# A change to a kernel

A Trainium2 kernel in raw Bass. Each change is traced through the code before it is run; then its result is given, and at the end why.

## The inputs

From the reference program:

~~~python
kernel_name = 'mk_audio_tower_d2_tok_audfeat768_r4_dc8526'
~~~

The reference program's inputs, by name, type and shape:

~~~text
x: float32 [16, 750, 192]
L0_tok_gamma: float32 [192]
L0_tok_beta: float32 [192]
L0_tok_w: float32 [192]
L0_tok_b: float32 [1]
L0_attn_log_lambda: float32 [192, 16]
L0_attn_Wd: float32 [192, 192]
L0_attn_bd: float32 [192]
L0_attn_WB: float32 [16, 192]
L0_attn_WC: float32 [16, 192]
L0_attn_Wout: float32 [192, 3072]
L0_attn_bout: float32 [192]
L0_ffn_gate_w: float32 [192, 16]
L0_ffn_gate_b: float32 [16]
L0_ffn_bias: float32 [16]
L0_ffn_Wu: float32 [16, 192, 128]
L0_ffn_bu: float32 [16, 128]
L0_ffn_Wg: float32 [16, 192, 128]
L0_ffn_bg: float32 [16, 128]
L0_ffn_Wd: float32 [16, 128, 192]
L0_ffn_bd: float32 [16, 192]
L0_ffn_sWu: float32 [192, 128]
L0_ffn_sbu: float32 [128]
L0_ffn_sWg: float32 [192, 128]
L0_ffn_sbg: float32 [128]
L0_ffn_sWd: float32 [128, 192]
L0_ffn_sbd: float32 [192]
L1_attn_w_qkv: float32 [576, 192]
L1_attn_b_qkv: float32 [576]
L1_attn_w_proj: float32 [192, 192]
L1_attn_b_proj: float32 [192]
L1_ffn_ln_w: float32 [192]
L1_ffn_w_router: float32 [192, 16]
L1_ffn_wi: float32 [16, 192, 768]
L1_ffn_wo: float32 [16, 768, 192]
~~~

## The kernel

This version passes the check below. Parts that the changes do not touch are left out, as marked.

~~~python
from contextlib import ExitStack
import concourse.bass as bass
from concourse import mybir
F32 = mybir.dt.float32
BF16 = mybir.dt.bfloat16
F32R = mybir.dt.float32r
I32 = mybir.dt.int32
U32 = mybir.dt.uint32
ALU = mybir.AluOpType
ACT = mybir.ActivationFunctionType
AX = mybir.AxisListType.X
NB, N_IN, D = 16, 750, 192
S = 525
T = NB * S
TP, TT = 105, 5
DS = D + 2
OFF = 512 - (S + 1) // 2
CUT = ((0, 512 - OFF), (512 - OFF, S))
KC, KT = 96, 2
def semaphores(nc, ctx, prefix):
    mine = []
    def sem(name):
        mine.append(nc.alloc_semaphore(prefix + name))
        return mine[-1]
# ... lines 25 to 30 left out
    def __init__(self, eng, sem, per=0, turn=0):
        self.eng, self.sem, self.base, self.n, self.per = eng, sem, turn * per, 0, per
# ... lines 33 to 39 left out
    def wait(self, back=0):
# ... lines 41 to 52 left out
NS, NU, NA = 16, 24, 128
NH = D - NA
def scan_constants(nc, ctx):
    sb = lambda name, shape, dt=F32: ctx.enter_context(nc.sbuf_tensor("ab_" + name, shape, dt))
    return {
        "ident": sb("ident", [128, 128]), "wdT": sb("wdT", [KC, KT, 256]), "wbcT": sb("wbcT", [KC, KT, 128]),
        "woutT": sb("woutT", [128, NU, D]), "nlam": sb("nlam", [128, NU]), "bdc": sb("bdc", [128, 2]),
        "bo": sb("bo", [TP, D]), "sel": sb("sel", [96, NU, 128], BF16),
    }
def token_selection(nc, x, gamma, beta, w, b0, score_d, h0, loglam, wd, bd, wb, wc, wout, bout, W):
    P, G = 125, N_IN // 125
    NP, RP, RS = NB // 2, 4, 2
    PER_S, PER_R = 3 + RSQRT_STEPS + 4, 3
    with ExitStack() as ctx:
        sb = lambda name, shape, dt=F32: ctx.enter_context(nc.sbuf_tensor("a_" + name, shape, dt))
        sem = semaphores(nc, ctx, "a_")
        xt = sb("xt", [P, 2 * RP, G, DS])
        prod = sb("prod", [P, 2, G * D])
        gam, bet, wr, bb = sb("gam", [P, D]), sb("bet", [P, D]), sb("wr", [P, D]), sb("bb", [P, 1])
# ... lines 72 to 80 left out
        both, over, place, base = sb("both", [P, G]), sb("over", [P, G]), sb("place", [P, G]), sb("base", [P, 1])
# ... lines 82 to 93 left out
        wd_n, wout_n = sb("wd_n", [KC, 2, D]), sb("wout_n", [KC, 2, D * NS])
        wb_n, wc_n = sb("wb_n", [NS, D]), sb("wc_n", [NS, D])
        w_hi = sb("w_hi", [KC, 2, NS // 2, 128])
        ll, la = sb("ll", [128, NU]), sb("la", [128, NU])
        pW = ctx.enter_context(nc.psum_tensor("a_pW", [128, 2, 512], F32))
        s_w, s_id0, s_id, s_wT, s_wTc, s_lam = (sem(n) for n in ("s_w", "s_id0", "s_id", "s_wT", "s_wTc", "s_lam"))
        NW = 1 + 2 + NU
        block = ctx.enter_context(nc.Block())
        @block.sync
        def _(sp):
            def weights():
# ... lines 105 to 108 left out
                sp.dma_start(ll[:, 0:NS], loglam[0:NA, :]).then_inc(s_w, 16)
                two = loglam[NA:D, :].rearrange("e (j t) -> t e j", t=2)
                for t in range(2):
                    sp.dma_start(ll[64 * t:64 * t + 64, NS:NU], two[t], allow_slow_non_contiguous=True).then_inc(s_w, 16)
                    sp.dma_start(W["bdc"][64 * t:64 * t + 64, 1:2], bd[NA:D].rearrange("(e a) -> e a", a=1)).then_inc(s_w, 16)
                sp.dma_start(W["bdc"][:, 0:1], bd[0:NA].rearrange("(e a) -> e a", a=1)).then_inc(s_w, 16)
                sp.dma_start(W["bo"][:, :], bout.rearrange("(a d) -> a d", a=1).broadcast_to([TP, D])).then_inc(s_w, 16)
# ... lines 116 to 123 left out
            for dst, src in ((gam, gamma), (bet, beta), (wr, w)):
                sp.dma_start(dst[:, :], src.rearrange("(a d) -> a d", a=1).broadcast_to([P, D])).then_inc(s_const, 16)
            sp.dma_start(bb[:, :], b0.rearrange("(a d) -> a d", a=1).broadcast_to([P, 1])).then_inc(s_const, 16)
            for m in range(1, RP - 1):
                rows(m)
            for m in range(NP):
# ... lines 130 to 136 left out
                sp.dma_start(srow[:, mine, :].rearrange("p q n -> p (q n)"),
                             score_d[2 * m:2 * m + 2].rearrange("(a q) n -> a (q n)", a=1).broadcast_to([P, 2 * N_IN]))\
# ... lines 139 to 141 left out
                elif m + RP - 2 < NP:
                    rows(m + RP - 2)
        @block.scalar
        def _(act):
# ... lines 146 to 159 left out
            def turned(n):
                act.wait_ge(s_wT, n + 1)
                if n == 0:
                    act.activation(W["wdT"][:, :, 0:D], pW[0:KC, 0, 0:2 * D].rearrange("p (c d) -> p c d", c=KT), ACT.Copy)
                    ins = act.activation(W["wdT"][:, :, D:256],
                                         pW[0:KC, 0, 0:2 * D].rearrange("p (c d) -> p c d", c=KT)[:, :, NA:D], ACT.Copy)
                elif n < 3:
                    c = n - 1
                    for g in range(3):
                        act.activation(W["wbcT"][:, c, 32 * g:32 * g + NS], pW[0:KC, n % 2, 0:NS], ACT.Copy)
                    ins = act.activation(W["wbcT"][:, c, 96:96 + NS], pW[0:KC, n % 2, NS:2 * NS], ACT.Copy)
                else:
                    ins = act.activation(W["woutT"][:, n - 3, :], pW[:, n % 2, 0:D], ACT.Copy)
# ... lines 173 to 194 left out
        def _(pool):
# ... lines 196 to 199 left out
            ident, sel = W["ident"], W["sel"]
            pool.memset(ident[:, :], 0.0).then_inc(s_id0, 1)
            pool.memset(sel[:, :, :], 0.0).then_inc(s_id0, 1)
            pool.memset(W["wbcT"][:, :, :], 0.0).then_inc(s_id0, 1)
# ... lines 204 to 206 left out
            for g in range(3):
                pool.wait_ge(s_id, 1 + 2 * g)
                m = sel[32 * g:32 * g + 32, 0:NS, :]
                pool.affine_select(out=m, in_=m, compare_op=ALU.not_equal, fill=1.0, base=0,
                                   pattern=[[-1, NS], [0, 128]], channel_multiplier=1).then_inc(s_id, 1)
                pool.wait_ge(s_id, 2 + 2 * g)
                m = sel[32 * g:32 * g + 32, NS:NU, :].rearrange("p j (t e) -> p j t e", t=2)
                pool.affine_select(out=m, in_=m, compare_op=ALU.not_equal, fill=1.0, base=0,
                                   pattern=[[-2, NS // 2], [-1, 2], [0, NH]], channel_multiplier=1).then_inc(s_id, 1)
            pool.wait_ge(s_w, 16 * 11)
            for r in range(2):
                pool.wait_ge(s_id, 7 + r)
                pool.tensor_copy(w_hi[:, r, :, :].rearrange("p j (t e) -> p (j t) e", t=2),
                                 wout_n[:, r, :].rearrange("p (d n) -> p n d", n=NS)[:, :, NA:D]).then_inc(s_id, 1)
            last_row = pool.to_reg(T - 1)
            for b in range(NB):
                slot = b % (2 * RP)
                pool.wait_ge(s_dest, b + 1)
                for g in range(G):
                    pool.indirect_dma_start(h0, bass.IndirectOffsetOnAxis(ap=dest[:, slot, g:g + 1], axis=0),
# ... lines 227 to 231 left out
        def _(pe):
            pe.wait_ge(s_id, 9)
            pe.wait_ge(s_w, 16 * 11)
            ident = W["ident"]
            w4 = wout_n[:, :, :].rearrange("p c (d n) -> p c n d", n=NS)
            for n in range(NW):
# ... lines 238 to 245 left out
                elif n < 3:
                    c = n - 1
                    pe.transpose(bank[0:KC, 0:NS], wb_n[:, c * KC:(c + 1) * KC], ident[0:NS, 0:NS])
                    ins = pe.transpose(bank[0:KC, NS:2 * NS], wc_n[:, c * KC:(c + 1) * KC], ident[0:NS, 0:NS])
                else:
                    u = n - 3
                    for r in range(2):
                        rows = w4[:, r, u, 0:NA] if u < NS else w_hi[:, r, u - NS, :]
# ... lines 254 to 256 left out
        def _(dve):
# ... lines 258 to 264 left out
            pre.after(v.tensor_tensor(cst[:, :], cst[:, :], bb[:, :], ALU.add))
            pre.after(v.memset(base[:, :], 0.5 * N_IN))
            def scores(m):
# ... lines 268 to 274 left out
                v.tensor_tensor(prod[:, :, :].rearrange("p q (g d) -> p (q g) d", g=G), x3,
                                gw[:, :].rearrange("p (a d) -> p a d", a=1).broadcast_to([P, 2 * G, D]), ALU.mult)\
# ... lines 277 to 330 left out
            v.scalar_tensor_tensor(W["nlam"][:, :], ll[:, :], -1.0, la[:, :], ALU.mult, ALU.subtract)
def at(turn, per, n):
    return turn * per + (CREDIT + n)
# ... lines 334 to 349 left out
def ssm(nc, h0, W, ct_d, h1, load_later):
    H0W, H1W = 263, S - 263
    HALF = [(0, H0W), (H0W, S)]
    RING = 4
    LAG = 2
    FS = 9
    GU, NG = 4, NU // 4
    FRONT_AT = {2 * s + 1: s for s in range(FS)}
    ACT_LAG, DVE_LAG = 4, 3
# ... lines 359 to 364 stand in the diff
        ps = lambda name, shape: ctx.enter_context(nc.psum_tensor("b_" + name, shape, F32))
        sem = semaphores(nc, ctx, "b_")
        ident, wdT, wbcT, woutT = W["ident"], W["wdT"], W["wbcT"], W["woutT"]
        nlam, bdc, bo, sel = W["nlam"], W["bdc"], W["bo"], W["sel"]
        h = sb("h", [TP, 2, TT, DS])
        hb = sb("hb", [TP, 2, TT, D])
        ho = sb("ho", [TP, 2, TT, D])
        xn = sb("xn", [TP, TT, D])
        xT = sb("xT", [KC, KT, S])
        za, zr, zl = sb("za", [128, 2, H0W]), sb("zr", [128, 2, H0W]), sb("zl", [128, 2, H0W])
        delta = sb("delta", [128, 2, 2, S])
        bs = sb("bs", [96, 2, S], BF16)
# ... lines 377 to 382 stand in the diff
        pA = ps("pA", [TP, 3, 512])
# ... lines 384 to 389 stand in the diff
        s = {n: sem("q_" + n) for n in names}
        s_aa = sem("s_aa")
        block = ctx.enter_context(nc.Block())
        v, a = nc.vector, nc.scalar
        def batches(eng, body):
            for k in range(2):
                body(k, 0, k, k == 0, False)
# ... lines 397 to 402 left out
        def _(sp):
            rows = lambda x, b: x[bass.ds(b * S, S), :].rearrange("(t p) d -> p t d", p=TP)
            for k in range(2):
                sp.dma_start(h[:, k, :, :], rows(h0, k)).then_inc(s_h[k], 16)
            def body(b, i, k, first, last, load):
                sp.wait_ge(s_ct[k], i * 32 + 32)
                for g in range(NG):
                    if not load and g in LATER_AT[k]:
                        load_later(sp, LATER_AT[k][g])
# ... lines 412 to 426 stand in the diff
                        sp.wait_ge(s["xn"], at(b, 1, 1))
                        sp.wait_ge(s["hb"], at(b, 1, 1))
                        sp.dma_start(h[:, k, :, :], rows(h0, b + 2)).then_inc(s_h[k], 16)
            def store(b, k):
                sp.wait_ge(s["fin"], at(b, 3, 3))
                sp.dma_start(rows(h1, b), ho[:, k, :, :]).then_inc(s_out[k], 16)
            for k in range(2):
# ... lines 434 to 442 left out
        def cb_count(g):
            return sum(16 if q * GU < NS else 32 for q in range(g % 3, g + 1, 3))
        CB_ALL = [cb_count(3 + q) for q in range(3)]
        @block.gpsimd
        def _(pool):
            for n in ("ys", "hb", "delta", "fin"):
                pool.sem_inc(s[n], CREDIT)
            def biased(b, i, k, c):
# ... lines 451 to 454 left out
                ins = pool.tensor_tensor(hb[:, k, 2 * c:2 * c + n, :], h[:, k, 2 * c:2 * c + n, 0:D],
                                         bo[:, :].rearrange("p (a d) -> p a d", a=1).broadcast_to([TP, n, D]), ALU.add)
                if c == 2:
                    ins.then_inc(s["hb"], 1)
            def step_width(b, k, step):
                q, half = (step - 3) // 2, (step - 3) % 2
                lo, hi = HALF[half]
                pool.wait_ge(s["ln"], at(b, 4, step - 2))
                pool.tensor_tensor(delta[:, k, q, lo:hi], zr[:, half, 0:hi - lo], zl[:, half, 0:hi - lo], ALU.add)\
                    .then_inc(s["delta"], 1)
# ... lines 465 to 470 left out
            def body(b, i, k, first, last):
                for u in range(NU):
                    g = u // GU
                    if u % GU == 0:
                        pool.wait_ge(s_cb[g % 3], b * CB_ALL[g % 3] + cb_count(g))
                    pool.wait_ge(s["hs"], at(b, NU, u + 1))
                    pool.wait_ge(s["wo"], at(b, NU, u + 1 - RING))
                    pool.tensor_tensor(ys[:, u % RING, :], hs[:, u % RING, :], cb[:, g % 3, u % GU, :],
# ... lines 479 to 481 left out
                    if not last and 3 <= FRONT_AT.get(u - DVE_LAG, FS) < 7:
# ... lines 483 to 492 left out
        def front_act(b, i, k, step, ln_ready=None):
            n = b * 1
            a_eng = nc.scalar
            a_eng.wait_ge(s["front"], at(b, FS, step + 1))
            if step < 3:
                if step == 1:
                    dst = xT[:, :, 4 * TP:S]
                    src = pF[0:KC, 0:2 * TP].rearrange("p (c l) -> p c l", c=2)
                else:
                    dst, src = xT[:, step // 2, 0:4 * TP], pF[0:KC, 0:4 * TP]
                a_eng.activation(dst, src, ACT.Copy).then_inc(s["faR"], 1)
            elif step < 7:
                q, half = (step - 3) // 2, (step - 3) % 2
                w = HALF[half][1] - HALF[half][0]
                if step == 3:
                    a_eng.wait_ge(s["delta"], at(b, 4, 0))
                else:
                    a_eng.wait_ge(s["delta"], at(b, 4, step - 4))
                a_eng.activation(za[:, half, 0:w], pF[:, 0:w], ACT.Abs, bias=bdc[:, q:q + 1]).then_inc(s_aa, 1)
                a_eng.activation(zr[:, half, 0:w], pF[:, 0:w], ACT.Relu, bias=bdc[:, q:q + 1]).then_inc(s["faR"], 1)
                base = b * 8 + 2 * (step - 3)
                a_eng.wait_ge(s_aa, base + 1)
                a_eng.activation(za[:, half, 0:w], za[:, half, 0:w], ACT.Exp, scale=-1.0).then_inc(s_aa, 1)
                a_eng.wait_ge(s_aa, base + 2)
                a_eng.activation(zl[:, half, 0:w], za[:, half, 0:w], ACT.Ln, bias=1.0).then_inc(s["ln"], 1)
            else:
# ... lines 519 to 529 stand in the diff
                half = step - 7
                lo, hi = HALF[half]
                a_eng = nc.scalar
                a_eng.wait_ge(s["bR"], at(b, 2, half + 1))
# ... lines 534 to 540 stand in the diff
            for t in range(TT):
                ins = nc.scalar.activation(xn[:, t, :], h[:, k, t, 0:D], ACT.Identity, bias=h[:, k, t, D + 1:D + 2],
                                           scale=h[:, k, t, D:D + 1])
            ins.then_inc(s["xn"], 1)
        def out_act(b, i, k):
            a_eng = nc.scalar
            a_eng.wait_ge(s["wo"], at(b, NU, NU))
            a_eng.wait_ge(s_out[k], i * 16)
            for c in range(3):
                n = 2 if c < 2 else 1
                a_eng.activation(ho[:, k, 2 * c:2 * c + n, :], pA[:, c, 0:n * D].rearrange("p (t d) -> p t d", t=n),
                                 ACT.Copy).then_inc(s["ev"], 1)
        @block.scalar
        def _(act):
            for n in ("faR", "b1", "b2", "ln", "ae", "xn", "ev"):
# ... lines 556 to 558 left out
            for step in range(FS):
                front_act(0, 0, 0, step)
                front_act_late(0, 0, 0, step)
            def body(b, i, k, first, last):
                for u in range(NU):
                    q = 0 if u < NS else 1
                    if u == 0:
                        act.wait_ge(s["delta"], at(b, 4, 4))
                    act.wait_ge(s["hs"], at(b, NU, u + 1 - RING))
                    act.activation(ae[:, u % RING, :], delta[:, k, q, :], ACT.Exp, scale=nlam[:, u:u + 1])\
                        .then_inc(s["ae"], 1)
# ... lines 570 to 581 left out
        def front_pe(b, i, k, step):
# ... lines 583 to 585 left out
            pe.wait_ge(s["faR"], at(b, FS, step))
            if step < 3:
# ... lines 588 to 591 left out
                for c, t, col in tiles:
                    ins = pe.transpose(pF[0:KC, col:col + TP], xn[:, t, c * KC:(c + 1) * KC], ident[0:TP, 0:TP])
            else:
                if step == 8:
                    pe.wait_ge(s["bR"], at(b, 2, 1))
                half = (step - 3) % 2
                lo, hi = HALF[half]
                for c in range(KT):
                    lhs = wdT[:, c, 128 * ((step - 3) // 2):][:, 0:128] if step < 7 else wbcT[:, c, :]
                    ins = pe.matmul(pF[:, 0:hi - lo], lhs, xT[:, c, lo:hi], start=(c == 0), stop=(c == KT - 1))
            ins.then_inc(s["front"], 1)
        @block.tensor
        def _(pe):
            for n in ("front", "B", "wo"):
                pe.sem_inc(s[n], CREDIT)
            for step in range(FS):
                front_pe(0, 0, 0, step)
# ... lines 609 to 615 stand in the diff
            def project(b, u):
                pe.wait_ge(s["ys"], at(b, NU, u + 1))
                for t in range(TT):
                    if u == 0 and t % 2 == 0:
                        pe.wait_ge(s["ev"], at(b, 3, t // 2 - 2))
                    into = pA[:, t // 2, (t % 2) * D:(t % 2 + 1) * D]
                    ins = pe.matmul(into, ys[:, u % RING, t * TP:(t + 1) * TP], woutT[:, u % NU, :],
                                    start=(u == 0 and t % 2 == 0), stop=(u % NU == NU - 1), skip_group_check=True)
                ins.then_inc(s["wo"], 1)
            for u in range(2):
# ... lines 626 to 634 stand in the diff
                    if u in FRONT_AT and not last:
                        front_pe(b + 1, i + k, 1 - k, FRONT_AT[u])
            batches(pe, body)
            for u in range(NU - LAG, NU):
                project(NB - 1, u)
        def front_dve(b, i, k, step):
            dve = nc.vector
# ... lines 642 to 648 stand in the diff
            dve = nc.vector
            if step >= 7:
                half = step - 7
                lo, hi = HALF[half]
                dve.wait_ge(s["b2"], at(b, 2, half + 1))
                v.tensor_tensor(bs[64:96, k, lo:hi], br[64:96, 0:hi - lo], b2[64:96, 0:hi - lo],
                                ALU.subtract)\
                    .then_inc(s["bs"], 1)
                dve.wait_ge(s["bs"], at(b, 2, half + 1))
        @block.vector
        def _(dve):
            for n in ("bR", "bs", "bm", "hs"):
                dve.sem_inc(s[n], CREDIT)
# ... lines 662 to 680 stand in the diff
                            front_dve_late(b + 1, i + k, 1 - k, FRONT_AT[u - DVE_LAG - 1])
                        if FRONT_AT.get(u - 2, 0) >= 7:
                            front_dve(b + 1, i + k, 1 - k, FRONT_AT[u - 2])
            batches(dve, body)
def dense_loads(nc, keep, wu, wg, swu, swg):
    E, HID, KA, KB = 16, 128, 128, D - 128
    EA = E + 1
    spare = keep.enter_context(nc.sbuf_tensor("cw_spare", [128, 13 * 4 * TP + EA * D], F32))
    raw = [spare[:, n * EA * HID:(n + 1) * EA * HID].rearrange("p (e n) -> p e n", e=EA) for n in range(4)]
    sem = semaphores(nc, keep, "cw_")
    s_raw = [sem(f"s_raw{n}") for n in range(5)]
    early = {"spare": spare, "raw": raw, "s_raw": s_raw}
    def load(sp, part):
# ... lines 694 to 700 left out
    early["load"] = load
    return early
def dense_experts(nc, early, keep, h1, gate_w, gate_b, bias, wu, bu, wg, bg, wd, bd, swu, sbu, swg, sbg, swd, sbd, wt_d, h2,
# ... lines 704 to 715 left out
    FS = 5
# ... lines 717 to 722 left out
    s_raw = early["s_raw"]
# ... lines 724 to 726 left out
    spare = early["spare"]
    wb = spare[:, 0:EA * N].rearrange("p (e n) -> p e n", e=EA)
    raws = [early["raw"][0], early["raw"][1], early["raw"][2], early["raw"][3],
            spare[:, GROUPS[3][0] * N:GROUPS[3][0] * N + EA * D].rearrange("p (e n) -> p e n", e=EA)]
    with keep, ExitStack() as ctx:
        sb = lambda name, shape, dt=F32: ctx.enter_context(nc.sbuf_tensor("c_" + name, shape, dt))
        ps = lambda name, shape: ctx.enter_context(nc.psum_tensor("c_" + name, shape, F32))
        sem = semaphores(nc, ctx, "c_")
# ... lines 735 to 761 left out
        pDQ, pF = ps("pD", [128, 3, 512]), ps("pF", [128, 512])
# ... lines 763 to 785 left out
        bank = lambda c, pair: (2 * c + pair) % 3
# ... lines 787 to 792 left out
        def _(sp):
            row = lambda x: x.rearrange("(a d) -> a d", a=1)
            for c in range(2):
                sp.dma_start(h[:, c, :, :], tiles(h1, c)).then_inc(s_h[c], 16)
# ... lines 797 to 800 left out
            sp.dma_start(gb_s[:, :], row(gate_b).broadcast_to([TP, E])).then_inc(s_w, 16)
            sp.dma_start(bi_s[:, :], row(bias).broadcast_to([TP, E])).then_inc(s_w, 16)
# ... lines 803 to 807 left out
            def weights(c, groups):
# ... lines 809 to 812 left out
                for g in groups:
                    lo, hi = GROUPS[g]
                    sp.wait_ge(s["ac"], at(c, EA, hi - EA))
                    src = wt_d[c, lo:hi, :].rearrange("(a e) n -> a (e n)", a=1)
                    sp.dma_start(wb[:, lo:hi, :].rearrange("p e n -> p (e n)"),
                                 src.broadcast_to([HID, (hi - lo) * N])).then_inc(s_wb[g], 16)
# ... lines 819 to 825 left out
            def body(c, i, k, last):
# ... lines 827 to 830 left out
                sp.dma_start(y[:, c % YR, :, :], tiles(h1, c)).then_inc(s_y[c % YR], 16)
# ... lines 832 to 836 left out
            def rows(c):
                if c < NC:
                    sp.wait_ge(s["xn1"], at(c - 2, 1, 1))
                    sp.dma_start(h[:, c % 2, :, :], tiles(h1, c)).then_inc(s_h[c % 2], 16)
            sp.dma_start(K["bv"][:, :], row(b_qkv[2 * D:3 * D]).broadcast_to([TP, D])).then_inc(s_bq, 16)
            sp.wait_ge(s_k0, 6)
            for j in range(4):
                src = b_qkv[0:2 * D].rearrange("(g j d) -> j d g", j=4, d=HD)[j]
                sp.dma_start(K["bqk"][HP * j:HP * j + HD, :], src, allow_slow_non_contiguous=True).then_inc(s_bq, 16)
# ... lines 846 to 917 left out
        def front_pe(c, i, k, step):
            pe = nc.tensor
            if step < 2:
# ... lines 921 to 925 left out
                for t in range(CT):
                    ins = pe.transpose(pF[:, t * TP:(t + 1) * TP], xn[:, t, step * KA:(step + 1) * KA],
                                       ident[0:TP, 0:TP])
            elif step == 2:
                pe.wait_ge(s["xT"], at(c, 2, 2))
                for t in range(CT):
                    for cc in range(KT):
                        ins = pe.matmul(pF[0:TP, t * E:(t + 1) * E], xT[:, k, cc, t * TP:(t + 1) * TP],
                                        gw_s[:, cc, :], start=(cc == 0), stop=(cc == KT - 1))
            elif step == 3:
                pe.wait_ge(s["w"], at(c, 1, 1))
                for t in range(CT):
                    ins = pe.transpose(pF[0:EA, t * TP:(t + 1) * TP], w[:, k, t, :], ident[0:TP, 0:TP])
# ... lines 939 to 947 left out
        def _(pe):
# ... lines 949 to 954 left out
            for step in range(2, FS - 1):
                front_pe(0, 0, 0, step)
            pe.wait_ge(s["wT"], at(0, 1, 1))
            for n in range(2):
                ins = pe.transpose(pF[:, n * EA:(n + 1) * EA], bn[:, n, :], ident[0:EA, 0:EA])
# ... lines 960 to 999 left out
            def body(c, i, k, last):
                for e in range(EA):
                    if e < EA - 1:
                        up_gate(c, k, e + 1)
                    elif last < 2:
                        up_gate(c + 1, 1 - k, 0)
                    if e == 1:
                        front_pe(c, i, k, FS - 1)
                    if e > 0:
                        down(c, k, e - 1)
                    elif c > 0:
# ... lines 1011 to 1016 left out
        def front_act(c, i, k, step):
            act = nc.scalar
            if step in (0, 1):
                act.wait_ge(s["front"], at(c, FS, step + 1))
                act.activation(xT[:, k, step, :], pF[:, 0:N], ACT.Copy).then_inc(s["xT"], 1)
            elif step == 3:
                act.wait_ge(s["front"], at(c, FS, 4))
                act.activation(wT[:, :], pF[0:EA, 0:N], ACT.Copy).then_inc(s["wT"], 1)
        def x_high(c, k):
# ... lines 1026 to 1028 left out
            act.activation(xp[HI][:, k, :, :], xT[:, k, :, :], ACT.Copy).then_inc(s["xh"], 1)
        def normalise(c, k, t):
            act = nc.scalar
            if t == 0:
                act.wait_ge(s["stat"], at(c, 1, 1))
                act.wait_ge(s["front"], at(c, FS, -3))
            ins = act.activation(xn[:, t, 0:D], h[:, k, t, :], ACT.Identity, bias=nb_[:, t:t + 1], scale=rs[:, t:t + 1])
            if t == CT - 1:
                ins.then_inc(s["xn1"], 1)
                act.wait_ge(s["xn1"], at(c, 1, 1))
                act.activation(xn[:, :, D:2 * KA], xn[:, :, KA:D], ACT.Copy).then_inc(s["xn"], 1)
# ... lines 1040 to 1054 left out
        def _(act):
            for n in ("xn1", "xn", "xT", "wT", "su", "exp", "xh", "hi", "zn"):
                act.sem_inc(s[n], CREDIT)
            def high_part(n):
                act.wait_ge(s_raw[n], 64 if n in (2, 3) else 32)
                act.activation(highs[n][:, :, :], raws[n][:, :, :], ACT.Copy).then_inc(s_hi, 1)
# ... lines 1061 to 1071 left out
            act.activation(bc[:, :, :], pF[:, 0:2 * EA].rearrange("p (n e) -> p n e", n=2), ACT.Copy)\
# ... lines 1073 to 1076 left out
            def body(c, i, k, last):
                for e in range(EA):
# ... lines 1079 to 1084 left out
                    act.activation(ap[HI][:, r, :], ac[:, r, :], ACT.Copy).then_inc(s["hi"], 1)
# ... lines 1086 to 1100 left out
        def statistics(c, i, k, part, st):
# ... lines 1102 to 1109 left out
            elif part == 1:
# ... lines 1111 to 1117 left out
            elif part == 2:
# ... lines 1119 to 1124 left out
        def result_statistics(c, part, st):
# ... lines 1126 to 1132 left out
            elif part == 1:
# ... lines 1134 to 1140 left out
            elif part == 2:
# ... lines 1142 to 1156 left out
        def ranks(st, x, n, steps=range(5)):
            shape = [TP, CT, n, n]
            mine = x.rearrange("p t (e a) -> p t e a", a=1).broadcast_to(shape)
            theirs = x.rearrange("p t (a f) -> p t a f", a=1).broadcast_to(shape)
            a, b = c1[:, :, 0:n, 0:n], c2[:, :, 0:n, 0:n]
            tr = tri[:, 0:n, 0:n].rearrange("p (a e) f -> p a e f", a=1).broadcast_to(shape)
            for step in steps:
                if step == 0:
                    st.after(v.tensor_tensor(a, theirs, mine, ALU.is_gt))
                elif step == 1:
                    st.after(v.tensor_tensor(b, theirs, mine, ALU.is_equal))
                elif step == 2:
                    st.after(v.tensor_tensor(b, b, tr, ALU.mult))
                elif step == 3:
# ... lines 1171 to 1173 left out
        def route(c, k, part, st):
            dve = nc.vector
            wide = lambda x, n=E: x[:, :].rearrange("p (t a) -> p t a", a=1).broadcast_to([TP, CT, n])
            flat = lambda x: x[:, :].rearrange("p (a e) -> p a e", a=1).broadcast_to([TP, CT, E])
            if part == 0:
                dve.wait_ge(s["front"], at(c, FS, 3))
                st.after(v.tensor_tensor(lg[:, :, :], pF[0:TP, 0:CT * E].rearrange("p (t e) -> p t e", t=CT),
# ... lines 1181 to 1183 left out
            elif part == 1:
# ... lines 1185 to 1191 left out
            elif part < 4:
                ranks(st, gs[:, :, :], G, range(2) if part == 2 else range(2, 5))
            elif part == 4:
                st.after(v.tensor_scalar(gm[:, :, :], rk[:, :, 0:G], 3.5, -3.0e38, ALU.is_gt, ALU.mult))
                pair = sm[:, :, :].rearrange("p t (g a) -> p t g a", a=2)
                st.after(v.tensor_tensor(pair, pair, gm[:, :, :].rearrange("p t (g a) -> p t g a", a=1)
                                         .broadcast_to([TP, CT, G, 2]), ALU.add))
            elif part < 10:
                ranks(st, sm[:, :, :], E, (part - 5,))
            else:
                st.after(v.tensor_scalar(rk[:, :, :], rk[:, :, :], 3.5, 2.5, ALU.is_lt, ALU.mult))
                dve.wait_ge(s["front"], at(c, FS, -FS - 1))
# ... lines 1204 to 1214 left out
        def _(dve):
# ... lines 1216 to 1272 left out
            def body(c, i, k, last):
                st = Steps(dve, s_ro, RP, c + 1)
                sv = Steps(dve, s_va, VP, c + 2)
                for e in range(EA):
                    if e < EA - 1:
                        hidden(c, k, e + 1)
                    elif last < 2:
# ... lines 1280 to 1310 left out
NHD, HD, HG = 12, 16, 3
# ... lines 1312 to 1315 left out
def attention_inputs(nc, xn_d, qk_d, vq_d, K):
    v = nc.vector
    with ExitStack() as both:
        xT = both.enter_context(nc.sbuf_tensor("ef_xT", [KC, NB, KT, S], BF16))
        vb = both.enter_context(nc.sbuf_tensor("ef_vb", [TP, NB, TT, D], F32))
        with ExitStack() as ctx:
            sb = lambda name, shape, dt=F32: ctx.enter_context(nc.sbuf_tensor("e_" + name, shape, dt))
            sem = semaphores(nc, ctx, "e_")
            ps = lambda name, shape, dt=F32: ctx.enter_context(nc.psum_tensor("e_" + name, shape, dt))
# ... lines 1325 to 1336 left out
            def _(sp):
                def load(b, i, k):
# ... lines 1339 to 1342 left out
                for k in range(2):
                    load(k, 0, k)
                def turn(b, i, k, last):
                    if b + 2 < NB:
                        load(b + 2, i + 1, k)
# ... lines 1348 to 1354 left out
            def _(pe):
# ... lines 1356 to 1366 left out
                def body(b, i, k, last):
                    pe.wait_ge(s["xT"], at(b, 1, 1))
                    for r in range(3):
# ... lines 1370 to 1372 left out
                        for lo, hi in CUT:
                            for c in range(KT):
                                ins = pe.matmul(pQ[:, r, OFF + lo:OFF + hi], K["wcT"][:, c, r * 128:(r + 1) * 128],
# ... lines 1376 to 1389 left out
            def _(act):
                for n in ("xT", "y"):
                    act.sem_inc(s[n], CREDIT)
                def columns(b, i, k):
                    act.wait_ge(s["tr"], at(b, 1, 1))
                    for c in range(KT):
                        ins = nc.scalar.activation(
                            xT[:, b, c, :].rearrange("p (t l) -> p t l", t=TT),
                            pT[:, c, 0:TT * (TP + 1)].rearrange("p (t l) -> p t l", t=TT)[:, :, 0:TP], ACT.Copy)
                    ins.then_inc(s["xT"], 1)
                columns(0, 0, 0)
                def body(b, i, k, last):
                    for r in range(3):
                        act.wait_ge(s["qk"], at(b, 3, r + 1))
                        act.wait_ge(s["max"], at(b, 3, r - 2))
                        nc.scalar.activation(y[:, r, :], pQ[:, r, OFF:OFF + S], ACT.Identity,
# ... lines 1406 to 1465 left out
                st0.after(v.scalar_tensor_tensor(K["cs"][:, :], K["sc"][:, 3:4], HD ** -0.5, K["sc"][:, 4:5],
                                                 ALU.mult, ALU.mult))
                st0.after(v.reciprocal(K["csi"][:, :], K["cs"][:, :]))
        with ExitStack() as ctx:
            sb = lambda name, shape, dt=F32: ctx.enter_context(nc.sbuf_tensor("f_" + name, shape, dt))
            sem = semaphores(nc, ctx, "f_")
            ps = lambda name, shape, dt=F32: ctx.enter_context(nc.psum_tensor("f_" + name, shape, dt))
# ... lines 1473 to 1545 left out
    sb = lambda name, shape, dt=F32: ctx.enter_context(nc.sbuf_tensor("k_" + name, shape, dt))
# ... lines 1547 to 1556 left out
QM, QR = 512, S - 512
NT = 17
ST = 20
def heads_apart(pool, sem, mask, n=1):
# ... lines 1561 to 1574 left out
def attention_heads(nc, scratch, K, O, wi_r, wo_r):
# ... lines 1576 to 1578 left out
    with ExitStack() as ctx:
        sb = lambda name, shape, dt=F32: ctx.enter_context(nc.sbuf_tensor("g_" + name, shape, dt))
        sem = semaphores(nc, ctx, "g_")
        RING, NQ = 4, HG * NT
# ... lines 1583 to 1600 left out
        def _(sp):
            def load(b, i, k):
# ... lines 1603 to 1649 left out
                    pool.tensor_tensor(stt[:, k, 0, c:c + 1], raw[:, k, c:c + 1], K["cs"][:, 0:1],
                                       ALU.mult).then_inc(s["mn"], 1)
# ... lines 1652 to 1657 left out
            pe.sem_inc(s["S"], CREDIT)
# ... lines 1659 to 1677 left out
        def _(act):
            act.sem_inc(s["exp"], CREDIT)
            act.wait_ge(s_i, 4)
            cs = act.alloc_register("g_cs")
# ... lines 1682 to 1720 left out
    with ExitStack() as ctx:
        sb = lambda name, shape, dt=F32: ctx.enter_context(nc.sbuf_tensor("h_" + name, shape, dt))
        sem = semaphores(nc, ctx, "h_")
        TN = HG * NT // 3
        W = 4 * 4 * QR + QR
# ... lines 1726 to 1825 left out
        def _(pe):
# ... lines 1827 to 1868 left out
            def rest(b, k, g, rows):
# ... lines 1870 to 1876 left out
                ins = pe.matmul(pR[:, 16 * QR:W], kt[:, k, g, :, :].rearrange("p j e -> p (j e)"), qk[:, k, g, QM:S],
# ... lines 1878 to 1895 left out
            def body(b, i, k, first, last):
                for n in range(TN):
                    if n + 1 < TN:
                        fill(b, i, k, n + 1)
                    elif last < 2:
# ... lines 1901 to 1903 left out
                    elif not first:
# ... lines 1905 to 1913 left out
        def _(act):
            for n in ("E", "Er"):
                act.sem_inc(s[n], CREDIT)
            cs = act.alloc_register("h_cs")
            act.reg_load(cs, K["cs"][0:1, 0:1].bitcast(I32))
# ... lines 1919 to 1921 left out
            def body(b, i, k, last):
                for n in range(TN):
                    act.wait_ge(s["S"], at(b, TN, n + 1))
                    act.wait_ge(s["P"], at(b, TN, n + 1 - EXR))
                    nc.scalar.activation(ex[:, (b * TN + n) % EXR, :], pS[:, (n + k) % 2, :, :].rearrange("p t l -> p (t l)"),
                                         ACT.Exp, scale=cs).then_inc(s["E"], 1)
                    if n - 1 in REST:
# ... lines 1929 to 1931 left out
                        nc.scalar.activation(exr[:, :], pR[:, 0:W], ACT.Exp, scale=cs).then_inc(s["Er"], 1)
# ... lines 1933 to 2019 left out
    sb = lambda name, shape, dt=F32: keep.enter_context(nc.sbuf_tensor("m_" + name, shape, dt))
    return sb("ident", [128, 128]), sb("wi_r", [128, 2, 768]), sb("wo_r", [128, 6, D]), sb("chunk", [1, 2, NCH], I32)
NCH, CROWS = 48, 256
def switch_experts(nc, O, O_held, keep, ident, wi_r, wo_r, chunk, K, b_proj, h2, ln_w, w_router, wi, wo, slots, out):
    E, F, CAP = 16, 768, 64
    FT = F // 128
    NT = NB * TT
# ... lines 2027 to 2040 left out
    with O_held, ExitStack() as ctx:
        sb = lambda name, shape, dt=F32: ctx.enter_context(nc.sbuf_tensor("n_" + name, shape, dt))
        ps = lambda name, shape: ctx.enter_context(nc.psum_tensor("n_" + name, shape, F32))
        sem = semaphores(nc, ctx, "n_")
# ... lines 2045 to 2078 left out
        def _(sp):
            wide = lambda x: x.rearrange("(a d) -> a d", a=1).broadcast_to([TP, D])
# ... lines 2081 to 2097 left out
        def _(pool):
# ... lines 2099 to 2103 left out
            def biased(m):
                pool.wait_ge(s_h[m % R], m // R * 16 + 16)
                x = base[:, m % R, :, :]
                pool.tensor_tensor(x, x, bp[:, :].rearrange("p (a d) -> p a d", a=1).broadcast_to([TP, TW, D]),
# ... lines 2108 to 2194 left out
        def _(act):
# ... lines 2196 to 2210 left out
            def bases(m):
                r = m % 2
                act.wait_ge(s_tok, 7)
                nc.scalar.activation(nx[:, r, :, SW - 1].bitcast(I32), tok[:, m * TW:(m + 1) * TW], ACT.Copy)
# ... lines 2215 to 2218 left out
            def copies(m, q):
                act.wait_ge(s["T"], at(m, 2, q + 1))
                act.wait_ge(s["L"], at(m, 1, 0))
                for lo in range(0, 2 * TT, 4):
                    w_ = min(4, 2 * TT - lo)
                    ins = nc.scalar.activation(xT[:, q * 2 * TT + lo:q * 2 * TT + lo + w_, :],
                                               pT[:, lo // 4, 0:w_ * TP].rearrange("p (n l) -> p n l", n=w_), ACT.Copy)
# ... lines 2226 to 2245 left out
        def _(dve):
            for n in ("oq", "y", "stat", "nrm", "lg", "oh", "dest", "prob", "ou"):
                dve.sem_inc(s[n], CREDIT)
            wide = lambda x: x[:, :].rearrange("p (t a) -> p t a", a=1).broadcast_to([TP, TW, E])
# ... lines 2250 to 2288 left out
            def normed(m):
                dve.wait_ge(s["xs"], at(m, 1, 1))
                x = nx[:, m % 2, :, 0:D]
                v.tensor_tensor(x, x, lnw[:, :].rearrange("p (a d) -> p a d", a=1).broadcast_to([TP, TW, D]), ALU.mult)\
                    .then_inc(s["nrm"], 1)
            def choice(m, st):
# ... lines 2295 to 2298 left out
                st.after(v.tensor_tensor(eq[:, :, :], eq[:, :, :], desc[:, :].rearrange("p (a e) -> p a e", a=1)
                                         .broadcast_to([TP, TW, E]), ALU.mult))
# ... lines 2301 to 2305 left out
            def destinations(m, st):
# ... lines 2307 to 2309 left out
                ahead = carry[:, k, :, :].rearrange("p q (a e) -> p q a e", a=1).broadcast_to([TP, 2, TT, E])
# ... lines 2311 to 2337 left out
            def chunk_list():
# ... lines 2339 to 2348 left out
                st.after(v.tensor_tensor(four, total.rearrange("p (e a) -> p e a", a=1).broadcast_to([1, E, 4]),
                                         least[:, :].rearrange("p (a n) -> p a n", a=1).broadcast_to([1, E, 4]), ALU.is_gt))
                st.after(v.tensor_reduce(need, four, AX, ALU.add))
                st.after(v.tensor_tensor_scan(upto, one, need, 0.0, ALU.mult, ALU.add))
                across = lambda x: x.rearrange("p (a e) -> p a e", a=1).broadcast_to([1, NCH, E])
                st.after(v.tensor_tensor(left, across(upto),
                                         step.rearrange("p (i a) -> p i a", a=1).broadcast_to([1, NCH, E]), ALU.is_le))
# ... lines 2356 to 2382 left out
    with ExitStack() as ctx:
        sb = lambda name, shape, dt=F32: ctx.enter_context(nc.sbuf_tensor("o_" + name, shape, dt))
        ps = lambda name, shape: ctx.enter_context(nc.psum_tensor("o_" + name, shape, F32))
        sem = semaphores(nc, ctx, "o_")
# ... lines 2387 to 2492 left out
        def _(act):
            act.sem_inc(s["xh"], CREDIT)
            act.sem_inc(s["hh"], CREDIT)
            def columns(c):
                act.wait_ge(s["T"], at(c, 1, 1))
                act.wait_ge(s["H"], at(c, 3, -3))
                nc.scalar.activation(xT[HI][:, c % 2, :, :], pT[:, :, :], ACT.Copy).then_inc(s["xh"], 1)
# ... lines 2500 to 2505 left out
            def high_in(c):
# ... lines 2507 to 2509 left out
                nc.scalar.activation(wi_s[HI][:, c % WR, :], raw_i[c % 2][:, 0, :], ACT.Copy).then_inc(s_ih, 1)
                nc.scalar.activation(wi_t[:, c % WR, :], raw_i[c % 2][:, 1, :], ACT.Copy).then_inc(s_ih, 1)
            def high_out(c):
# ... lines 2513 to 2515 left out
                nc.scalar.activation(wo_s[:, c % WR, :, HI, :], raw_o[c % 2][:, :, :], ACT.Copy).then_inc(s_oh, 1)
# ... lines 2517 to 2604 left out
def trunk(nc, x, tok_gamma, tok_beta, tok_w, tok_b, ssm_lam, ssm_wd, ssm_bd, ssm_wb, ssm_wc, ssm_wout, ssm_bout,
          gate_w, gate_b, gate_bias, wu, bu, wg, bg, wd, bd, swu, sbu, swg, sbg, swd, sbd,
          w_qkv, b_qkv, w_proj, b_proj, ln_w, w_router, wi, wo, out):
    dram = lambda name, shape, dt=F32: nc.dram_tensor("dram_" + name, shape, dt, kind="Internal").ap()
    h0 = dram("h0", (T, DS))
    h1, h2 = (dram(f"h{n}", (T, D)) for n in range(1, 3))
    scratch = {
        "xn": dram("xn", (NB * TT, TP, D)),
        "qk": dram("qk", (NB, 128, 6 * S), BF16),
        "vq": dram("vq", (NB, S, NHD * HP), BF16), "st": dram("st", (NB, 128, 2 * HG * ST)),
        "slots": dram("slots", (16 * NB * 64 + 512, SW)),
    }
    with ExitStack() as lasting:
        K = attention_constants(nc, lasting)
        dense_held = ExitStack()
        early = dense_loads(nc, dense_held, wu, wg, swu, swg)
        with ExitStack() as held:
# ... lines 2622 to 2628 stand in the diff
        with ExitStack() as keep:
            ident, wi_r, wo_r, chunk = first_weights(nc, keep)
            O_held = ExitStack()
            O = O_held.enter_context(nc.sbuf_tensor("hn_o", [128, NB, HG, S], F32))
            attention_heads(nc, scratch, K, O, wi_r, wo_r)
            switch_experts(nc, O, O_held, keep, ident, wi_r, wo_r, chunk, K, b_proj, h2, ln_w, w_router, wi, wo,
                           scratch["slots"], out)
_INS = ['x', 'L0_tok_gamma', 'L0_tok_beta', 'L0_tok_w', 'L0_tok_b',
# ... lines 2637 to 2642 left out
def kernel(**inputs):
# ... lines 2644 to 2649 left out
    for name in _INS:
        a = _np.ascontiguousarray(inputs[name])
# ... lines 2652 to 2659 left out
~~~

## The check

Each version is built for the chip and then run in the instruction-level simulator with its race detector on. The run must end, and the outputs must be finite and agree with the reference within bounds. A version can fail by a data race, a semaphore race, a deadlock, NaN or inf, wrong values, a read of memory that it has not written, or a refusal by the build. The simulator fills memory that was never written with NaN and refuses most reads of bytes that still belong to an earlier tile. The race detector takes semaphore waits and drains, with what follows from them, as order. Queue order serves between TensorE's matmuls and transposes, except in the row-tile case below; on another engine it does not order a compute instruction's write after an earlier compute instruction's read, whatever the distance. It also counts as data races, when nothing orders them, two engines on one PSUM bank and 32-partition quadrant, reads included; two matmuls from different row tiles of one tiling mode into one bank and quadrant; and two Pool instructions in which different Q7 cores both read or both write the same 16 partitions, the cores being counted from each operand's start partition. A wait on an engine's compute instruction covers its earlier compute instructions. Most reads of SBUF or PSUM bytes last written under another tensor's name are refused, padding included.

## Change 1, to the kernel above

~~~diff
--- before.py
+++ after.py
@@ -359,6 +359,8 @@
     HB_AT = {14: 0, 17: 1, 20: 2}
     SUM_AT = {3: 0, 5: 1, 7: 2}
     OUT_AT = 4
+    INPUT_AT = {2: 0, 3: 1}
+    B0, C0 = 64, 32
     LATER_AT = ({2: 0}, {0: 1})
     with ExitStack() as ctx:
         sb = lambda name, shape, dt=F32: ctx.enter_context(nc.sbuf_tensor("b_" + name, shape, dt))
@@ -377,6 +379,7 @@
         br, b2 = sb("br", [96, H0W]), sb("b2", [96, H0W], BF16)
         cs = sb("cs", [128, 2, S])
         cb = sb("cb", [128, 3, GU, S])
+        bb = sb("bb", [128, (NU - NS) // GU, GU, S])
         ae, hs, ys = (sb(n, [128, RING, S]) for n in ("ae", "hs", "ys"))
         pB = ps("pB", [128, 2, 1024])
         pF = ps("pF", [128, 512])
@@ -384,6 +387,7 @@
         s_h = [sem(f"s_h{k}") for k in range(2)]
         s_cb = [sem(f"s_cb{k}") for k in range(3)]
         s_ct = [sem(f"s_ct{k}") for k in range(2)]
+        s_bb = [sem(f"s_bb{q}") for q in range((NU - NS) // GU)]
         s_out = [sem(f"s_out{k}") for k in range(2)]
         names = ("xn", "front", "faR", "b1", "bR", "b2", "bs", "ln", "delta", "B", "bm", "ae", "hs", "ys",
                  "wo", "ev", "fin", "hb")
@@ -412,15 +416,21 @@
                     n_dma = 16 if g * GU < NS else 32
                     sp.wait_ge(s["ys"], at(b, NU, (g - 2) * GU))
                     if g * GU < NS:
-                        src = ct_d[b, g * GU:(g + 1) * GU, :].rearrange("(a n) l -> a (n l)", a=1)
+                        src = ct_d[b, C0 + g * GU:C0 + (g + 1) * GU, :].rearrange("(a n) l -> a (n l)", a=1)
                         sp.dma_start(cb[:, g % 3, :, :].rearrange("p n l -> p (n l)"),
                                      src.broadcast_to([128, GU * S])).then_inc(s_cb[g % 3], 16)
                     else:
                         j = g * GU - NS
                         for t in range(2):
-                            src = ct_d[b, 2 * j:2 * j + 2 * GU, :].rearrange("(n t) l -> t n l", t=2)
+                            src = ct_d[b, C0 + 2 * j:C0 + 2 * j + 2 * GU, :].rearrange("(n t) l -> t n l", t=2)
                             sp.dma_start(cb[64 * t:64 * t + 64, g % 3, :, :],
                                          src[t:t + 1].broadcast_to([64, GU, S])).then_inc(s_cb[g % 3], 16)
+                    if g in INPUT_AT:
+                        q = INPUT_AT[g]
+                        for t in range(2):
+                            src = ct_d[b, 2 * q * GU:2 * (q + 1) * GU, :].rearrange("(n t) l -> t n l", t=2)
+                            sp.dma_start(bb[64 * t:64 * t + 64, q, :, :],
+                                         src[t:t + 1].broadcast_to([64, GU, S])).then_inc(s_bb[q], 16)
                     if g == 3 and not first:
                         store(b - 1, 1 - k)
                     if g == NG - 1 and load:
@@ -519,11 +529,11 @@
                 half = step - 7
                 lo, hi = HALF[half]
                 if half == 0:
-                    a_eng.wait_ge(s["B"], at(b, NU, -NU))
+                    a_eng.wait_ge(s["B"], at(b, NS, -NS))
                 a_eng.activation(bs[:, k, lo:hi], pF[0:96, 0:hi - lo], ACT.Copy).then_inc(s["b1"], 1)
                 if half == 0:
                     a_eng.wait_ge(s_ct[k], i * 32)
-                a_eng.activation(cs[96:96 + NS, k, lo:hi], pF[96:96 + NS, 0:hi - lo], ACT.Copy)\
+                a_eng.activation(cs[B0:B0 + C0 + NS, k, lo:hi], pF[B0:B0 + C0 + NS, 0:hi - lo], ACT.Copy)\
                     .then_inc(s["faR"], 1)
         def front_act_late(b, i, k, step):
             if step >= 7:
@@ -534,7 +544,7 @@
                 a_eng.activation(bs[32:64, k, lo:hi], br[32:64, 0:hi - lo], ACT.Copy)
                 a_eng.activation(b2[64:96, 0:hi - lo], br[64:96, 0:hi - lo], ACT.Copy).then_inc(s["b2"], 1)
                 a_eng.wait_ge(s["faR"], at(b, FS, step + 1))
-                a_eng.dma_start(ct_d[b, :, lo:hi], cs[96:96 + NS, k, lo:hi]).then_inc(s_ct[k], 16)
+                a_eng.dma_start(ct_d[b, :, lo:hi], cs[B0:B0 + C0 + NS, k, lo:hi]).then_inc(s_ct[k], 16)
         def front_ln_act(b, i, k):
             nc.scalar.wait_ge(s_h[k], i * 16 + 16)
             nc.scalar.wait_ge(s["front"], at(b, FS, 0))
@@ -609,7 +619,7 @@
             def spread(b, k, u):
                 if u == 0:
                     pe.wait_ge(s["bs"], at(b, 2, 2))
-                pe.wait_ge(s["hs"], at(b, NU, u + 1 - 2))
+                pe.wait_ge(s["hs"], at(b, NU, u - 1 if u > 1 else NS - 1 + u - NU))
                 for lo, hi in CUT:
                     ins = pe.matmul(pB[:, u % 2, OFF + lo:OFF + hi], sel[:, u, :], bs[:, k, lo:hi], start=True, stop=True)
                 ins.then_inc(s["B"], 1)
@@ -626,9 +636,9 @@
                 spread(0, 0, u)
             def body(b, i, k, first, last):
                 for u in range(NU):
-                    if u < NU - 2:
+                    if u < NS - 2:
                         spread(b, k, u + 2)
-                    elif not last:
+                    elif u >= NU - 2 and not last:
                         spread(b + 1, 1 - k, u + 2 - NU)
                     if u >= LAG or not first:
                         project(b, u - LAG)
@@ -642,7 +652,7 @@
             if step >= 7:
                 half = step - 7
                 lo, hi = HALF[half]
-                dve.wait_ge(s["b1"], at(b, 2, half + 1))
+                dve.wait_ge(s["faR"], at(b, FS, step + 1))
                 v.tensor_tensor(br[:, 0:hi - lo], pF[0:96, 0:hi - lo], bs[:, k, lo:hi], ALU.subtract)\
                     .then_inc(s["bR"], 1)
         def front_dve_late(b, i, k, step):
@@ -662,19 +672,24 @@
             for step in range(FS):
                 front_dve(0, 0, 0, step)
                 front_dve_late(0, 0, 0, step)
+            def inputs(u):
+                return pB[:, u % 2, OFF:OFF + S] if u < NS else bb[:, (u - NS) // GU, (u - NS) % GU, :]
             def weigh(b, k, u):
                 if u == 0:
                     dve.wait_ge(s["delta"], at(b, 4, 4))
-                dve.wait_ge(s["B"], at(b, NU, u + 1))
-                v.tensor_tensor(pB[:, u % 2, OFF:OFF + S], delta[:, k, 0 if u < NS else 1, :], pB[:, u % 2, OFF:OFF + S],
-                                ALU.mult).then_inc(s["bm"], 1)
+                if u < NS:
+                    dve.wait_ge(s["B"], at(b, NS, u + 1))
+                elif (u - NS) % GU == 0:
+                    dve.wait_ge(s_bb[(u - NS) // GU], b * 32 + 32)
+                x = inputs(u)
+                v.tensor_tensor(x, delta[:, k, 0 if u < NS else 1, :], x, ALU.mult).then_inc(s["bm"], 1)
             def body(b, i, k, first, last):
                 for u in range(NU):
                     weigh(b, k, u)
                     dve.wait_ge(s["ae"], at(b, NU, u + 1))
                     dve.wait_ge(s["bm"], at(b, NU, u + 1))
                     dve.wait_ge(s["ys"], at(b, NU, u + 1 - RING))
-                    v.tensor_tensor_scan(hs[:, u % RING, :], ae[:, u % RING, :], pB[:, u % 2, OFF:OFF + S], 0.0,
+                    v.tensor_tensor_scan(hs[:, u % RING, :], ae[:, u % RING, :], inputs(u), 0.0,
                                          ALU.mult, ALU.add).then_inc(s["hs"], 1)
                     if not last:
                         if u - DVE_LAG - 1 in FRONT_AT:
@@ -2622,7 +2637,7 @@
             W = scan_constants(nc, held)
             token_selection(nc, x, tok_gamma, tok_beta, tok_w, tok_b, dram("score", (NB, N_IN)), h0,
                             ssm_lam, ssm_wd, ssm_bd, ssm_wb, ssm_wc, ssm_wout, ssm_bout, W)
-            ssm(nc, h0, W, dram("ct", (NB, 16, S)), h1, early["load"])
+            ssm(nc, h0, W, dram("ct", (NB, 48, S)), h1, early["load"])
         dense_experts(nc, early, dense_held, h1, gate_w, gate_b, gate_bias, wu, bu, wg, bg, wd, bd, swu, sbu, swg, sbg, swd, sbd,
                       dram("wt", (T // (4 * TP), 17, 4 * TP)), h2, w_qkv, b_qkv, w_proj, scratch["xn"], K)
         attention_inputs(nc, scratch["xn"], scratch["qk"], scratch["vq"], K)
~~~

### Trace

1. Hunks in order.
   - Constants: `INPUT_AT`, `B0=64`, `C0=32`.
   - New SBUF `bb` [128,2,4,525] and semaphores `s_bb[0..1]`.
   - Sync: C reads move to DRAM rows `C0+...`; B loads from rows 0..15 fill `bb`.
   - ACT: `B` count becomes NS per turn; `cs` copy and `ct_d` store widen to partitions 64:112.
   - PE: `spread` has a new `hs` wait and runs only for u<16.
   - DVE: `front_dve` waits on `faR`; `weigh` and the scan read `inputs(u)`.
   - trunk: `ct` has 48 rows.

2. Rows of `ct_d`. `wbcT` columns 32g:32g+16 hold B for g=0..2 and 96:112 hold C, over `pool.memset(W["wbcT"]...0.0)`. The matmul writes all 128 partitions of `pF`: 64..79 are B, 80..95 zero, 96..111 C. The copy takes 64:64+32+16=112, so rows 0..15 are B, 16..31 zeros, 32..47 C. No byte of the 48 partitions is unwritten when the DMA reads it. C reads at `C0+g*4` cover 32..47, and the paired form with j=0,4 covers 32..39 and 40..47. These indices agree.

3. Is the state order in `bb` that of `sel`? `sel` for u=16+j places partition 2j+t in half t. The load q takes rows 8q..8q+7 as (n t), so `bb[64t.., q, n]` gets row 2(4q+n)+t, and `inputs(16+j)` picks q=j//4, n=j%4. For u=21, j=5: q=1, n=1, rows 10 and 11, equal to 2j+t.

4. Are the B rows landed before the load? `sp.wait_ge(s_ct[k], i*32+32)` opens the body; two stores of 16 each make 32 per use of k, so both halves have landed. The Trainium skill's DMA page says only the full increment means landed; this waits for the full total.

5. Reuse of `bb`. Batch b+1 loads q=0 at g=2 after `ys >= at(b+1,24,0)`, meaning all 24 pool products of batch b. Pool unit 23 waited for `hs` 24, which is the last scan, and that scan waited on `bm`. So the in-place multiply and the scans of `bb` finished. For q=1, g=3 the bound is 4 higher. Ordered in both.

6. Count of `s_bb[q]`. Each batch adds 32; DVE waits `b*32+32` at u=16 and u=20: batch 0 needs 32, batch 7 needs 256, batch 15 needs 512. Can batch b+1's increments help batch b's wait? They are issued only after batch b's ys, hence after DVE passed it. No mixing. The sync load depends at most on ys 4 of the same batch, while DVE needs it at u=16 or 20, so there is no cycle.

7. Count of `B`. Prologue spreads 0,1; body u=0..13 spreads 2..15; u=14..21 none; u=22,23 spread 0,1 of the next. That is 16 per batch, matching `at(b,NS,u+1)`. For the last batch, u=22,23 add none, as needed.

8. Reuse of `pB`. For u=2..15 the wait is hs u-1, the scan of u-2 in the same slot. For u=0 it is 15-24=-9: count 15 of the previous batch, so scan 14 (slot 0) is done. For u=1 it is -8: count 16, scan 15 (slot 1). Meanwhile DVE on units 16..23 touches only `bb`, so PE and DVE do not share a `pB` bank. At b=0 the values are CREDIT-9 and CREDIT-8, met after DVE's credit increment.

9. Reuse of `bs`. ACT waits `at(b,16,-16)`: all spreads of b-2 complete, the last users of slot k. With b=2 that is CREDIT+16, exactly batch 0. The next spread of unit 0 waits `bs` at(b,2,2), unchanged.

10. PSUM bank of `pF`. The ACT copy now reads quadrants 2 and 3 while DVE subtracts from 0:96, which includes quadrant 2; under the old `b1` wait the two could overlap. The PSUM page of the Trainium skill makes even reads by two engines on one bank and quadrant collide. DVE now waits `faR >= at(b,9,step+1)`, incremented on that very copy, at both step 7 and step 8. The copy follows `b1`'s instruction on ACT, so `bs` is also written. Next toucher: PE step 8 waits `bR` 1, so DVE has left the bank; ACT's step 8 read waits `front` 9. After step 8, a later PE step 0 follows the spread wait on `bs`, which follows the DVE read. Closed.

11. Could the `faR` wait deadlock? ACT issues `b1`, waits `s_ct[k] >= i*32` (stores of b-2, issued by ACT earlier), then copies. Nothing there needs this DVE step. The late part waits `bR`, which then comes. DVE at u=17 takes step 7, at u=19 late 7 and step 8, at u=21 late 8. ACT's placement lines are left out, but `faR` is signalled in the same `front_act` call as `b1`.

12. `cs`: the widened copy overwrites slot k after both b-2 stores; the store waits on own `faR`. Start partition 64 with 48 partitions matches on source and destination, and dimension 0 alone carries partitions.

13. Removed PE waits. Between u=14 and 21 PE no longer waits on hs; `project(b,u-2)` still waits ys u-1, which contains hs u-1. `front_pe` writes `pF` behind `faR` and its other waits, untouched.

14. New DVE operands: `delta` and `bb` both SBUF at partition 0, output in place elementwise; the scan takes `ae` and `bb`, both at partition 0. The `bm` wait separates write and scan; `bm` still gains 24 per batch.

15. Space. `bb` adds 16800 bytes. Printed ssm tensors sum to 120950, scan constants 29032, `cw_spare` 34896: 184878 bytes of about 208 KiB. That leaves about 28,000 for `K`, whose allocation lines are left out; its printed members look modest, but the total cannot be closed.

16. Values: B for the second channel group is now the fp32 original rather than a sum of bf16 parts, so the error does not grow.

17. Forecast: no fault was found. The riskiest new access is ACT's read of `pF` quadrant 2 beside DVE's subtraction, closed by `dve.wait_ge(s["faR"], at(b, FS, step + 1))`. The next is the reload of `bb`, closed by the sync wait on `ys`. The residual doubt is the unseen size of `K`. The version is expected to pass.

Verdict before the run: it passes the check (chance of passing: 88 in 100).

### Result

The version passed the check. It also gave the right result on a Trainium2 chip.

## Why change 1 passed

A near version failed with a data race:

~~~text
PsumBankConflict: PSUM bank conflict (core 0): DVE READ(b_pF) and the earlier Activation READ(b_pF) both use PSUM bank 4, partitions 64-95, and nothing orders them: the earlier instruction is Activation instruction #256 and engine DVE is only synchronized with Activation instructions through #255.
Prior Instruction I-2970 : ACT Activation wait:S[b_s_ct0]>=0 out=[dt.float32@b_cs_set+67200:[[1050, 48], [1, 263]]] in=[dt.float32@b_pF_set+32768:[[512, 48], [1, 263]], 0, 1, 0] func=ActivationFunctionType.Copy  update:S[b_q_faR]++1
[cut]
~~~

From that version to this one:

~~~diff
--- before.py
+++ after.py
@@ -360,5 +360,5 @@
     SUM_AT = {3: 0, 5: 1, 7: 2}
     OUT_AT = 4
-    INPUT_AT = {1: 0, 2: 1}
+    INPUT_AT = {2: 0, 3: 1}
     B0, C0 = 64, 32
     LATER_AT = ({2: 0}, {0: 1})
@@ -428,5 +428,4 @@
                     if g in INPUT_AT:
                         q = INPUT_AT[g]
-                        sp.wait_ge(s["hs"], at(b, NU, NS + (q + 1) * GU - NU))
                         for t in range(2):
                             src = ct_d[b, 2 * q * GU:2 * (q + 1) * GU, :].rearrange("(n t) l -> t n l", t=2)
@@ -654,5 +653,5 @@
                 half = step - 7
                 lo, hi = HALF[half]
-                dve.wait_ge(s["b1"], at(b, 2, half + 1))
+                dve.wait_ge(s["faR"], at(b, FS, step + 1))
                 v.tensor_tensor(br[:, 0:hi - lo], pF[0:96, 0:hi - lo], bs[:, k, lo:hi], ALU.subtract)\
                     .then_inc(s["bR"], 1)
~~~

The easiest place to break is PSUM tensor `pF` at front steps 7 and 8. In the kernel before the change, ACT's second copy read `pF[96:96 + NS, ...]`, quadrant 3 only. DVE's subtraction reads `pF[0:96, ...]`, quadrants 0 to 2, so waiting for `b1`, which the first copy signals, was enough.

The change widens the second copy to `B0:B0 + C0 + NS`, partitions 64 to 111, and so puts ACT in quadrant 2 beside DVE. The PSUM page of the Trainium skill and the check both count two engines in one bank and quadrant as a conflict, reads included.

`dve.wait_ge(s["faR"], at(b, FS, step + 1))` waits for the widened copy itself. It also covers the earlier `b1` copy that wrote `bs`.

The near version kept `dve.wait_ge(s["b1"], at(b, 2, half + 1))`. Its message names DVE READ(b_pF) against Activation instruction #256, bank 4, partitions 64-95, with DVE synchronized only through #255. I-2970 writes `b_cs_set` over 48 partitions and updates `b_q_faR`, so it is the widened copy; #255 is likely the `b1` copy. Replacing that wait is the only differing line that orders this pair.

The `bb` reload is kept safe separately by `sp.wait_ge(s["ys"], at(b, NU, (g - 2) * GU))`, which at g = 2 requires all 24 products of every earlier batch.

The trace in hindsight. The forecast was right. Step 10 decided it: it named quadrant 2, the overlap under the old `b1` wait, and the `faR` wait that closes it, as the near version's message confirms. The recount agrees: 16 `B` increments per batch, `s_bb` targets 32, 256 and 512, `hs` offsets -9 and -8, and 120950 + 29032 + 34896 = 184878 bytes of about 208 KiB. Step 15 left the size of `K` open because its allocation lines are left out; the accepted build settles that everything fits. Step 11 noted that ACT's placement is left out; the completed run settles the deadlock doubt.

To carry over. When a PSUM read is widened across partitions, list the 32-partition quadrants that it newly enters, and check that any other engine reading or writing there is ordered before or after the widened instruction itself and not only the one before it.
